# A change to a kernel

A Trainium2 kernel in raw Bass. Each change is traced through the code before it is run; then its result is given, and at the end why.

## The inputs

The reference program's inputs, by name, type and shape:

~~~text
x: float32 [6250, 128]
src: int32 [200000]
dst: int32 [200000]
edge_weight: float32 [200000]
L0_gnn_enc_w1: float32 [16, 4]
L0_gnn_enc_b1: float32 [16]
L0_gnn_enc_w2: float32 [8, 16]
L0_gnn_enc_b2: float32 [8]
L0_gnn_in_w: float32 [128, 128]
L0_gnn_in_b: float32 [128]
L0_gnn_lin_w1: float32 [128, 128]
L0_gnn_att_src1: float32 [8, 16]
L0_gnn_att_dst1: float32 [8, 16]
L0_gnn_att_edge1: float32 [8, 16]
L0_gnn_lin_edge_w1: float32 [128, 8]
L0_gnn_bias1: float32 [128]
L0_gnn_lin_w2: float32 [128, 128]
L0_gnn_att_src2: float32 [8, 16]
L0_gnn_att_dst2: float32 [8, 16]
L0_gnn_att_edge2: float32 [8, 16]
L0_gnn_lin_edge_w2: float32 [128, 8]
L0_gnn_bias2: float32 [128]
L0_gnn_g1: float32 [128]
L0_gnn_bn1: float32 [128]
L0_gnn_g2: float32 [128]
L0_gnn_bn2: float32 [128]
L0_gnn_jk_w: float32 [128, 384]
L0_gnn_jk_b: float32 [128]
L1_gnn_msg_w: float32 [256, 128]
L1_gnn_msg_b: float32 [128]
L1_gnn_msg_g: float32 [128]
L1_gnn_msg_beta: float32 [128]
L1_gnn_upd_w: float32 [256, 128]
L1_gnn_upd_b: float32 [128]
L1_gnn_upd_g: float32 [128]
L1_gnn_upd_beta: float32 [128]
L1_gnn_gate_w: float32 [128, 1]
L1_gnn_gate_b: float32 [1]
~~~

## The kernel

This version passes the check below. Parts that the changes do not touch are left out, as marked.

~~~python
import math
import concourse.bass as bass
from concourse import mybir
from contextlib import ExitStack, contextmanager
P = 128
N, E, F = 6250, 200000, 128
H, C = 8, 16
HID = 16
NB = -(-N // P)
NPAD = NB * P
LAST = N - (NB - 1) * P
TILES = -(-E // P)
G = 4
U = 4
AHEAD = 3
CH = P // H
HALF = P // 2
assert CH == G * U
SLOTS = -(-(TILES + NB - 1) // CH) * CH
# ... lines 20 to 35 left out
BIG = 1e30
EPS = 1e-5
SLOPE = 0.2
ROW1 = F + F + H + 1
ROW2 = F + H
DCOL1 = F + H + 2
AW = F + H + H + 1
REGION = -(-max(NB * ROW1, NW * WCOL) // 64) * 64
ARENA = 3 * REGION + 3480
# ... lines 45 to 47 left out
AX = mybir.AxisListType
ET = mybir.EngineType
class Relay:
    def __init__(self, sem, by=1):
        self.sem, self.by, self.n = sem, by, 0
    def after(self, *engines):
        for e in engines:
            if self.n:
                e.wait_ge(self.sem, self.n)
    def done(self, instruction):
        instruction.then_inc(self.sem, self.by)
        self.n += self.by
    def step(self, engine, emit):
        self.after(engine)
        self.done(emit())
class Build:
    def __init__(self, nc, ctx):
        self.nc, self.ctx, self.sems, self.used = nc, ctx, ctx, []
        self.pool, self.act, self.pe, self.dve, self.sp = nc.gpsimd, nc.scalar, nc.tensor, nc.vector, nc.sync
        self.arrived = [self.sem(f"rows_arrived{u}") for u in range(ROWS_MOST)]
# ... lines 68 to 70 left out
    def dram(self, name, shape, dt=fp32):
        return self.nc.dram_tensor(name, shape, dt, kind="Internal").ap()
    @contextmanager
    def phase(self):
        self.used = []
        with ExitStack() as self.sems:
            yield
            self.barrier()
            for s in self.used:
                self.pool.sem_clear(s)
        self.barrier()
    def sem(self, name):
# ... lines 83 to 85 left out
    def relay(self, name):
        return Relay(self.sem(name))
    def dmas(self, name):
        return Relay(self.sem(name), 16)
    def loop_wait(self, engine, sem, i, per, plus):
        engine.wait_ge(sem, i * per + plus)
    def barrier(self):
        self.nc.all_engine_barrier()
def table(region, width, at=0):
    return region[:, at:at + NB * width].rearrange("p (b w) -> p b w", w=width)
def rows(dram):
    return dram.rearrange("(b p) w -> p b w", p=P)
def constants(K):
    K.ident = K.sb("ident", [P, P])
    K.iota = K.sb("iota", [P, P])
    K.ones = K.sb("ones", [P, P])
    K.ident_bf = K.sb("ident_bf", [P, P], bf16)
    K.W2 = K.sb("W_node2", [P, F + 2 * H])
    K.JK = K.RA[:, 2 * NB * F:2 * NB * F + 3 * F].rearrange("p (s o) -> p s o", o=F)
    K.WM = K.sb("W_msg_upd", [P, 4, F])
# ... lines 106 to 108 left out
    K.vecs = K.sb("vectors", [P, len(names), F])
    K.vec = {n: K.vecs[:, k, :] for k, n in enumerate(names)}
    K.gate_b = K.sb("gate_b", [P, 1])
    K.Wbd = K.sb("enc_w1_diag", [4 * CH, 2, P])
    K.b1rep = K.sb("enc_b1_rep", [P, 1])
    K.Vbd = K.sb("edge_alpha_diag", [P, 2, 2, P])
    K.Vrep = K.sb("edge_alpha_rep", [P, 2, H])
    K.crow = K.sb("edge_alpha_const_row", [P, 2, H])
    K.to_right = K.sb("chunks_to_right", [P, H, CH + 1])
    K.to_left = K.sb("chunks_to_left", [P, H, CH + 1])
    K.carry = K.sb("last_chunk_to_carry", [P, H, CH + 1])
    K.SRC = K.sb("slot_src", [P, SLOTS + SRC_SPARE], i32)
    K.DL = K.sb("slot_local_dst", [P, SLOTS + SRC_SPARE], bf16)
    K.a_node = K.sb("a_src_a_dst", [P, NB, 2 * H])
    K.rows1, K.h0, K.h1 = K.dram("rows1", [NPAD, ROW1]), K.dram("h0", [NPAD, F]), K.dram("h1", [NPAD, F])
    K.rows2 = K.dram("rows2", [NPAD, ROW2])
def load(queue, relay, dst, src):
    relay.done(queue.dma_start(dst, src))
def column(vector):
    return vector.rearrange("(a f) -> a f", f=1)
def row_of(vector):
    return vector.rearrange("(a f) -> a f", a=1)
# ... lines 131 to 133 left out
        at = NB * DCOL1
        self.stage = R[:, at:at + NB * (ROW1 - F)].rearrange("p (b w) -> p b w", b=NB)
        at += NB * (ROW1 - F)
        self.h0 = table(R, F, at)
# ... lines 138 to 153 left out
        self.w1_rep = w[0:4 * CH, 830:830 + HID]
# ... lines 155 to 167 left out
        self.squares = p[:, 1300:1300 + P]
        self.minus_five = R[0:1, NB * DCOL1:NB * DCOL1 + H * P]
        assert at + 1440 <= 2 * REGION
        at = 2 * REGION + (NB + 1) * AW
# ... lines 172 to 176 left out
        self.x_T = R[:, at + 400:at + 400 + 6 * P].rearrange("p (u w) -> p u w", u=2)
# ... lines 178 to 180 left out
        self.step = R[0:1, at:at + VISITS].bitcast(i16)
# ... lines 182 to 186 left out
def prepare(K, D, edges):
    pool, pe, dve, sp, act, nc = K.pool, K.pe, K.dve, K.sp, K.act, K.nc
    T = Setup(K, edges)
    made, filled, cleared, copied_a = (K.relay(n) for n in ("const_made", "filled", "pass_cleared", "a_src_kept"))
    last_in, x_in, first_in, rows_in, rest_in = (K.dmas(n) for n in (
        "last_dst_in", "x_in", "first_weights_in", "edge_rows_kept", "weights_in"))
    block_out, block_back, keys_out, h0_out, sent, keys_first, ends_out, ends_in, links_out, wt_out = (K.dmas(n) for n in (
# ... lines 194 to 198 left out
    K.by_dst = table(K.RL, DCOL1)
    K.keys = K.dram("slot_keys", [2, (NW + 1) * CH * H * P])
    firsts, lasts = K.dram("chunk_firsts", [NW * CH + 2]), K.dram("chunk_lasts", [NW * CH + 2])
    K.links = K.dram("chunk_links", [NW, 4 * CH + 2])
    K.wt_dram = K.dram("slot_weight", [P, SLOTS])
# ... lines 204 to 206 left out
    K.slot_words, K.pair_words = slot_words[0:1, :].bitcast(i32), pair_words[0:1, :].bitcast(i32)
# ... lines 208 to 230 left out
    for to in (K.to_right, K.to_left, K.carry):
        cleared.done(pool.memset(to[:, :, :], 0.0))
    last_dst = D["dst"][0:FT * P].rearrange("(t e) -> t e", e=P)[:, P - 1:P]
    with nc.allow_non_contiguous_dma("one destination of every tile"):
        load(sp, last_in, T.lasts_i[:, 0:FT // P], last_dst[0:FT // P * P, :].rearrange("(c p) a -> p (c a)", p=P))
        load(sp, last_in, T.lasts_i[0:FT % P, FT // P:SC], last_dst[FT // P * P:FT, :])
    load_x(K, D, K.by_dst[:, :, 0:F], x_in)
    for a, flat in enumerate((D["src"], D["dst"], D["edge_weight"].bitcast(i32))):
        load(sp, rows_in, edge_rows[0:TILES - 1, a, :], flat[0:full].rearrange("(t e) -> t e", e=P))
        load(sp, rows_in, edge_rows[TILES - 1:TILES, a, 0:E - full], flat[full:E].rearrange("(t e) -> t e", t=1))
# ... lines 241 to 248 stand in the diff
    load(act, first_in, T.encb2, column(D["L0_gnn_enc_b2"]))
    load(act, first_in, K.vec["L0_gnn_in_b"], row_of(D["L0_gnn_in_b"]).broadcast_to([P, F]))
# ... lines 251 to 256 stand in the diff
    first_in.after(dve, pe)
    fold_attention(K, T, fold, 0, T.W1)
    last_in.after(dve)
    filled.after(dve)
    blocks_of_slots(K, T, place)
# ... lines 262 to 270 left out
        erows.done(pool.indirect_dma_start(out=T.erow_flat[:, c, :], out_offset=None,
                                           in_=edge_rows.rearrange("t a e -> t (a e)"),
                                           in_offset=bass.IndirectOffsetOnAxis(ap=T.tile_i[:, c:c + 1], axis=0)))
    K.arrived_before[ROWS_MOST - 1] += erows.n
    x_in.after(pe, act)
    filled.after(pe)
    fold.after(pe)
# ... lines 278 to 292 stand in the diff
    copied_a.done(pool.tensor_copy(K.a_node[:, :, 0:H], T.stage[:, :, F:F + H]))
    erows.after(act, dve, pe)
    multiplied.after(act)
    srcs.done(act.activation(T.srcf, T.erow[:, :, 0, :].bitcast(i32), ACT.Copy))
    turned = K.relay("slots_turned")
# ... lines 298 to 311 left out
    with nc.allow_non_contiguous_dma("both ends of every chunk, once"):
        for of, k, e in ((firsts, 0, 0), (lasts, 1, P - 1)):
            lanes = T.dstf[k * HALF:(k + 1) * HALF, :, e:e + 1]
            load(sp, ends_out, of[1:1 + whole * HALF].rearrange("(c m a) -> m c a", m=HALF, a=1), lanes[:, 0:whole, :])
            load(sp, ends_out, column(of[1 + whole * HALF:1 + whole * HALF + left]), lanes[0:left, whole, :])
            for k1 in range(2):
                load(sp, ends_out, of[1 + (NW - 1) * CH:1 + NW * CH].rearrange("(m k a) -> m k a", k=2, a=1)[:, k1, :],
# ... lines 319 to 325 stand in the diff
    srcs.after(pe)
    slot_columns(K, turned, wts, T.WT, T.erow[:, :, 2, :], act, 8)
    h0_out.after(sp)
    wts.after(sp)
    load(sp, wt_out, K.wt_dram, T.WT)
# ... lines 331 to 333 left out
    cleared.after(dve)
    place.after(pe)
    fold_rest(K, T, fold)
    ends_in.after(dve)
    h0_out.after(dve)
# ... lines 339 to 345 stand in the diff
    for relay in (made, filled, cleared, fold, place, srcs, words, wts, turned, evacuated, copied, squared, multiplied, copied_a,
                  links_out, wt_out, sent, h0_out, keys_first):
        relay.after(pe, act, dve, sp)
def attention_weights(K, T, D, queue, relay, l, W):
    load(queue, relay, W[:, 0:F], D[f"L0_gnn_lin_w{l}_T"])
    load(queue, relay, T.lin[:, l - 1, :], D[f"L0_gnn_lin_w{l}"])
    load(queue, relay, T.edge[:, l - 1, :], D[f"L0_gnn_lin_edge_w{l}"])
    for k, what in enumerate(("src", "dst", "edge")):
        load(queue, relay, T.att_col[:, 3 * (l - 1) + k:3 * (l - 1) + k + 1],
             D[f"L0_gnn_att_{what}{l}"].rearrange("h (c a) -> (h c) a", a=1))
def keep_keys(K, T, relay, c):
    sp, whole = K.sp, SLOTS // P
# ... lines 358 to 370 left out
def blocks_of_slots(K, T, place):
# ... lines 372 to 380 left out
    for c in range(SC):
        place.step(dve, lambda: dve.tensor_scalar(T.junk, T.thresh, T.sidx[:, c:c + 1], 0.0, ALU.is_le, ALU.add,
                                                  accum_out=T.blk[:, c:c + 1]))
# ... lines 384 to 388 left out
def node_rows(K, T, sent, h0_out):
    pe, act, dve, sp = K.pe, K.act, K.dve, K.sp
    turned, copied, multiplied, evacuated, squared = (K.relay("nodes_" + x) for x in (
        "turned", "copied", "multiplied", "evacuated", "squared"))
    groups = [range(b, min(b + 3, NB)) for b in range(0, NB, 3)]
    def turn(g):
        n = len(groups[g])
        if g >= 2:
            pe.wait_ge(copied.sem, g - 1)
# ... lines 398 to 400 left out
        act.wait_ge(turned.sem, g + 1)
        if g >= 2:
            act.wait_ge(multiplied.sem, g - 1)
        copied.done(act.activation(T.x_T[:, g % 2, 0:n * P], K.ps[:, g % 2, 0:n * P], ACT.Copy))
    turn(0)
    for g, blocks in enumerate(groups):
        if g + 1 < len(groups):
            turn(g + 1)
        n, b0 = len(blocks), blocks[0]
        out = K.ps[:, 2 + 3 * (g % 2):2 + 3 * (g % 2) + n, 0:F + 2 * H + F]
        pe.wait_ge(copied.sem, g + 1)
        if g >= 2:
            pe.wait_ge(evacuated.sem, g - 1)
        for j in range(n):
            last = pe.matmul(out[:, j, :], T.x_T[:, g % 2, j * P:(j + 1) * P], T.W1, start=True, stop=True)
        multiplied.done(last)
        for b in blocks:
            squared.step(act, lambda: act.activation(T.squares, K.by_dst[:, b, 0:F], ACT.Square,
                                                     accum_out=T.stage[:, b, F + H:F + H + 1]))
# ... lines 420 to 426 stand in the diff
        evacuated.done(dve.tensor_tensor(T.h0[:, b0:b0 + n, :], out[:, :, F + 2 * H:],
                                         K.vec["L0_gnn_in_b"].unsqueeze(1).broadcast_to([P, n, F]), ALU.add))
        if g % 4 == 3 or g == len(groups) - 1:
            a, z = groups[g // 4 * 4][0], blocks[-1] + 1
            evacuated.after(sp)
# ... lines 432 to 462 left out
    pe, dve, ps = K.pe, K.dve, K.ps
# ... lines 464 to 478 left out
def fold_rest(K, T, fold):
    pe, dve, ps = K.pe, K.dve, K.ps
# ... lines 481 to 500 left out
    fold.done(dve.tensor_reduce(means[:, 4:5], K.vec["L1_gnn_msg_b"], AX.X, ALU.add))
    fold.done(dve.tensor_reduce(means[:, 5:6], K.vec["L1_gnn_upd_b"], AX.X, ALU.add))
# ... lines 503 to 512 left out
    for l in (0, 1):
        for q in (0, 1):
            half = K.Vbd[:, l, q, q * (P // 2):(q + 1) * (P // 2)].rearrange("p (d h) -> p d h", h=H)
# ... lines 516 to 518 left out
    dve, sp = K.dve, K.sp
    s = K.relay("links_steps")
    w1 = CH + 1
    k0, after, lasts, previous = (T.ends[:, k, :] for k in range(4))
    goes, goes_on, whole, both = (T.ends[:, k, :] for k in range(4, 8))
# ... lines 524 to 537 left out
def project(K, name, sources, width, evacuate):
    pe, act, dve = K.pe, K.act, K.dve
    transposed, copied = K.relay(name + "_transposed"), K.relay(name + "_copied")
    multiplied, evacuated = K.relay(name + "_multiplied"), K.relay(name + "_evacuated")
    units = [(b, k) for b in range(NB) for k in range(len(sources))]
    def transpose(q):
        b, k = units[q]
        if q >= 2:
            pe.wait_ge(copied.sem, q - 1)
        transposed.done(pe.transpose(K.ps[:, q % 2, 0:P], sources[k][0][:, b, :], K.ident[:, :]))
        act.wait_ge(transposed.sem, q + 1)
        if q >= 2:
            act.wait_ge(multiplied.sem, q - 1)
        copied.done(act.activation(K.xT[:, q % 2, :], K.ps[:, q % 2, 0:P], ACT.Copy))
    transpose(0)
    for q, (b, k) in enumerate(units):
        if q + 1 < len(units):
            transpose(q + 1)
        pe.wait_ge(copied.sem, q + 1)
        if k == 0 and b >= 2:
            pe.wait_ge(evacuated.sem, b - 1)
        multiplied.done(pe.matmul(K.ps[:, 2 + b % 2, 0:width], K.xT[:, q % 2, :], sources[k][1],
                                  start=k == 0, stop=k == len(sources) - 1))
        if k == len(sources) - 1:
            dve.wait_ge(multiplied.sem, q + 1)
            evacuated.done(evacuate(b, K.ps[:, 2 + b % 2, 0:width]))
def load_x(K, D, out, relay):
    cut = (NB - 1) * P
    relay.done(K.sp.dma_start(out[:, 0:NB - 1, :], D["x"][0:cut, :].rearrange("(b p) w -> p b w", p=P)))
    relay.done(K.sp.dma_start(out[0:LAST, NB - 1, :], D["x"][cut:N, :]))
class Event:
    def __init__(self, K, name):
        self.K, self.sems = K, [K.sem(f"{name}{u}") for u in range(U)]
        for sem in self.sems:
            K.dve.sem_inc(sem, 1)
# ... lines 573 to 578 left out
        self.K, self.sems, self.each, self.before = K, sems, 16 * each, before
# ... lines 580 to 589 left out
        self.K, self.source, self.buffer, self.freed = K, source, buffer, freed
# ... lines 591 to 594 left out
        K, pool = self.K, self.K.pool
# ... lines 596 to 603 left out
    def __init__(self, K, name, onehot, onehotT, psT, used, weighted=None, scattered=None):
        self.K, self.onehot, self.onehotT, self.psT = K, onehot, onehotT, psT
        self.used, self.weighted, self.scattered = used, weighted, scattered
        self.made, self.transposed, self.out = (Event(K, f"{name}_onehot_{x}") for x in ("made", "transposed", "transposed_out"))
        self.weights_in = Event(K, name + "_onehot_weighted") if weighted is not None else None
    def make(self, i, v):
        K, dve = self.K, self.K.dve
# ... lines 611 to 617 left out
        K, act = self.K, self.K.act
# ... lines 619 to 624 left out
    def transpose(self, i, v):
        K, pe, act = self.K, self.K.pe, self.K.act
        self.made.wait(pe, i, v)
        self.out.wait(pe, i, v - 1)
        for j in range(G):
            last = pe.transpose(self.psT[v % 2][:, j, :], self.onehot[:, v % U, j, :], K.ident_bf[:, :])
        last.then_inc(self.transposed.at(v), 1)
        self.transposed.wait(act, i, v)
        self.used.wait(act, i, v - U)
        act.activation(self.onehotT[:, v % U, :, :], self.psT[v % 2], ACT.Copy).then_inc(self.out.at(v), 1)
# ... lines 635 to 646 left out
    _, values = K.nc.values_load_multi_w_load_instructions(words[0:1, first:first + count], engines=[kind],
                                                           skip_runtime_bounds_check_because=WITHIN)
# ... lines 649 to 655 left out
        self.K, self.spans = K, [list(s) for s in spans]
# ... lines 657 to 674 left out
        self.K, self.first = K, first
        self.row = ROW1 if first else ROW2
        self.dcol, self.d0 = (DCOL1, F) if first else (H, 0)
        self.xs0, self.as0 = (F, 2 * F) if first else (0, F)
        self.rows = 5 if first else 20
        acc0 = 2 * REGION
        spans = [(NB * DCOL1 if first else 0, acc0), (acc0 + (NB + 1) * AW, ARENA)]
        small = Arena(K, [ARENA - 1568, ARENA])
# ... lines 683 to 693 left out
        self.acc = K.RF[:, 0:(NB + 1) * AW].rearrange("p (b w) -> p b w", w=AW)
        K.acc = self.acc[:, 0:NB, :]
        self.rowbuf = A.take(self.rows, G, self.row)
        self.xs = A.take(16, G, F) if first else None
# ... lines 698 to 705 left out
        self.raw, self.L, self.T = A.take(WCOL), A.take(WCOL), A.take(WCOL)
# ... lines 707 to 714 left out
        ps = K.ps
# ... lines 716 to 726 left out
        self.made, self.transposed, self.turned, self.selected = event("made"), event("transposed"), event("turned"), event("selected")
        self.consumed, self.xs_copied, self.cast, self.columns = event("consumed"), event("xs_copied"), event("cast"), event("columns")
        self.weighted, self.scattered, self.added, self.rescaled = event("weighted"), event("scattered"), event("added"), event("rescaled")
# ... lines 730 to 733 left out
        self.lowered, self.topped, self.expd, self.refd = event("lowered"), event("topped"), event("expd"), event("refd")
# ... lines 735 to 738 left out
        self.kept = [K.sem(f"{n}edge2_kept{u}") for u in range(2)]
        self.each = 48 if first else 64
        self.before = list(K.arrived_before)
# ... lines 742 to 760 left out
    pool, K = E.K.pool, E.K
# ... lines 762 to 774 left out
    sp, K = E.K.sp, E.K
# ... lines 776 to 956 left out
def edge_act_softmax(E, z, p):
# ... lines 958 to 963 left out
    if p == 1 and E.first:
        act.wait_ge(E.hid, z + 1)
        for q in range(2):
            last = act.activation(E.hidden[:, q, 0:w], E.s1[:, q * WCOL:q * WCOL + w], ACT.Relu,
                                  bias=K.b1rep[:, 0:1], accum_out=K.hidden_sums[:, q, z:z + 1])
        last.then_inc(E.hid_out, 1)
    if p == 2 and E.first:
# ... lines 971 to 975 left out
        act.activation(E.e2[:, b, 0:w], E.s0[:, 0:w], ACT.Copy).then_inc(E.e2_out, 1)
    if p == 3:
# ... lines 978 to 980 left out
        act.activation(E.spread, breaks.unsqueeze(2).broadcast_to([1, 2, H, CH + 1]), ACT.Copy).then_inc(E.spread_out, 1)
    if p == 5:
        act.wait_ge(E.lowered, z + 1)
        act.activation(E.L[:, 0:w], E.L[:, 0:w], ACT.Exp).then_inc(E.expd, 1)
# ... lines 985 to 991 left out
    if p == 7 and z:
        act.wait_ge(E.diffed, z)
        act.activation(E.f, E.f, ACT.Exp).then_inc(E.f_out, 1)
def edge_dve(E):
    dve, K = E.K.dve, E.K
    for t in range(-3, VISITS + 18):
# ... lines 998 to 1000 left out
        if 0 <= u < VISITS:
            z, q = u // SPAN, u % SPAN
            w = E.w_ps[:, 0:slots_each(z) * P].rearrange("p (s h) -> p s h", h=H)[:, q * G:q * G + G, :]
            if E.first:
                dve.wait_ge(E.xs_copied, u + 1)
                xs = E.xs[:, u % 16, :, :]
            else:
                xs = E.rowbuf[:, u % E.rows, :, 0:F]
            dve.wait_ge(E.w_in, z + 1)
            at_least(dve, E.scattered, 2 * (u - 1))
            by_head = lambda x: x.rearrange("p g (h c) -> p g h c", c=C)
# ... lines 1012 to 1015 left out
        if 0 <= v < VISITS:
            at_least(dve, E.cast, v - ONEHOTS + 1)
            dve.tensor_tensor(E.onehot[:, v % ONEHOTS, :, :], E.iota.unsqueeze(1).broadcast_to([P, G, P]),
                              K.DL[:, v * G:v * G + G].unsqueeze(2).broadcast_to([P, G, P]), ALU.is_equal
                              ).then_inc(E.made, 1)
# ... lines 1021 to 1051 left out
def edge_rescale(E, u, block):
    dve, z = E.K.dve, u // SPAN
    dve.wait_ge(E.rescale_mm, z)
    dve.wait_ge(E.added, 2 * u)
    row = E.acc[:, bass.ds(block, 1), :].rearrange("p b w -> p (b w)")
    message = row[:, 0:F].rearrange("p (h c) -> p h c", c=C)
    dve.scalar_tensor_tensor(message, E.s1[:, 0:H].unsqueeze(2).broadcast_to([P, H, C]), 1.0, message, ALU.add, ALU.mult)
    dve.scalar_tensor_tensor(row[:, F:F + H], E.s1[:, 0:H], 1.0, row[:, F:F + H], ALU.add, ALU.mult).then_inc(E.rescaled, 1)
    dve.wait_ge(E.rescaled, z)
def edge_add(E, u, k, block):
# ... lines 1062 to 1064 left out
    row = E.acc[:, bass.ds(block, 2), :].rearrange("p b w -> p (b w)")
    dve.tensor_tensor(row, row, E.psB(k), ALU.add).then_inc(E.added, 1)
def edge_dve_softmax(E, z, p):
# ... lines 1068 to 1072 left out
    if p == 2:
# ... lines 1074 to 1077 left out
        dve.tensor_scalar(in_first, keys, keys[:, 0:1], -BIG, ALU.not_equal, ALU.mult).then_inc(E.marked, 1)
        dve.tensor_scalar(in_last, keys, keys[:, w - 1:w], -BIG, ALU.not_equal, ALU.mult).then_inc(E.marked, 1)
        dve.wait_ge(E.marked, 4 * z + 1)
        dve.tensor_scalar(starts[:, 1:w], ends[:, 0:w - 1], -BIG, None, ALU.mult).then_inc(E.marked, 1)
    if p == 3:
# ... lines 1083 to 1090 left out
        dve.scalar_tensor_tensor(L, raw, SLOPE, raw, ALU.mult, ALU.max).then_inc(E.leaked, 1)
        dve.wait_ge(E.leaked, z + 1)
        dve.tensor_tensor_scan(out=M, data0=starts, data1=L, initial=-BIG, op0=ALU.add, op1=ALU.max).then_inc(E.scanned, 1)
# ... lines 1094 to 1096 left out
    if p == 4:
# ... lines 1098 to 1101 left out
        dve.tensor_tensor_scan(out=flat(E.chain), data0=flat(E.spread), data1=E.s1[0:1, 0:2 * H * (CH + 1)],
                               initial=-BIG, op0=ALU.add, op1=ALU.max).then_inc(E.chained, 1)
        dve.wait_ge(E.chained, z + 1)
        got = E.chain[:, :, :, 0:CH].rearrange("a q h c -> a q c h")
# ... lines 1106 to 1109 left out
    if p == 5:
# ... lines 1111 to 1118 left out
        dve.tensor_tensor(L, L, M, ALU.subtract).then_inc(E.lowered, 1)
        at_least(dve, E.wt, z)
        dve.tensor_tensor(T, M, ends, ALU.mult).then_inc(E.topped, 1)
    if p == 7 and z:
        dve.wait_ge(E.refd, z)
        at_least(dve, E.rescale_mm, z - 1)
        dve.tensor_tensor(E.f, E.link[:, 0, 0, :], E.s1[0:1, 0:H], ALU.subtract).then_inc(E.diffed, 1)
# ... lines 1126 to 1142 left out
    edge_side_loads(E)
    edge_pe(E)
    edge_act(E)
    edge_dve(E)
def first_pass(K, D):
    E = Pass(K, 1)
# ... lines 1149 to 1155 stand in the diff
class Adder:
    def __init__(self, K, name, acc, psum, scattered, parts, span=1):
        self.K, self.acc, self.psum, self.scattered, self.parts, self.span = K, acc, psum, scattered, parts, span
        self.added = [Event(K, f"{name}_added{j}_") for j in range(parts)]
    def emit(self, i, v, j, block):
        dve = self.K.dve
        if j == 0:
            self.scattered.wait(dve, i, v)
        self.added[j - 1].wait(dve, i, v if j else v - 1)
        row = self.acc[:, bass.ds(block, self.span), :].rearrange("p b w -> p (b w)")
        dve.tensor_tensor(row, row, self.psum(v, j), ALU.add).then_inc(self.added[j].at(v), 1)
class Sheet:
# ... lines 1168 to 1171 left out
    def after(self, *engines):
        for r in [self.s] + self.runs:
            r.after(*engines)
    def step(self, engine, emit):
        self.after(engine)
        self.s.done(emit())
# ... lines 1178 to 1182 left out
    def tt(self, out, a, b, op):
        self.each(self.K.dve, lambda e, o, x, y: e.tensor_tensor(o, x, y, op), out, a, b,
                  last=self.K.pool if op in (ALU.add, ALU.subtract, ALU.mult) else None)
    def ts(self, out, a, x, y, op0, op1=None):
        self.each(self.K.dve, lambda e, o, i: e.tensor_scalar(o, i, x, y, op0, op1) if op1 is not None
                  else e.tensor_scalar(o, i, x, None, op0), out, a)
    def stt(self, out, a, x, b, op0, op1):
        self.each(self.K.dve, lambda e, o, i, y: e.scalar_tensor_tensor(o, i, x, y, op0, op1), out, a, b)
    def sum(self, out, a):
        self.each(self.K.dve, lambda e, o, i: e.tensor_reduce(o, i, AX.X, ALU.add), out, a)
    def copy(self, out, a):
        self.each(self.K.dve, lambda e, o, i: e.tensor_copy(o, i), out, a)
    def act(self, out, a, func, **kw):
        self.each(self.K.act, lambda e, o, i: e.activation(o, i, func, **kw), out, a)
    def reciprocal(self, out, a):
        self.each(self.K.dve, lambda e, o, i: e.reciprocal(o, i), out, a)
# ... lines 1199 to 1212 left out
    def layernorm(self, x, tmp, small, g=None, b=None):
        self.center(x, small)
        self.scale_rows(x, tmp, small, g, b)
def wide(small):
    return small.unsqueeze(2).broadcast_to([P, NB, F])
def by_column(vector):
# ... lines 1219 to 1299 stand in the diff
    dve, sp = K.dve, K.sp
    K.x1, K.prow = K.dram("x1", [NPAD, F]), K.dram("msg_rows", [NPAD, 3 * F], bf16)
    h0, h1 = table(K.RA, F), table(K.RA, F, NB * F)
    h2, x1 = table(K.RL, F), table(K.RL, F, NB * F)
    xin, tmp = table(K.RF, F), table(K.RF, F, NB * F)
    row = K.node_small[:, 0, :]
# ... lines 1306 to 1308 left out
    K.barrier()
    S.tt(x1, x1, by_column(K.vec["L0_gnn_jk_b"]), ALU.add)
    S.layernorm(x1, tmp, row)
    K.barrier()
    d.done(sp.dma_start(rows(K.x1), x1))
    pt, qt = table(K.RA, F), table(K.RL, F)
    def evacuate(b, ps):
        dve.tensor_copy(pt[:, b, :], ps[:, 0:F])
        return dve.tensor_tensor(qt[:, b, :], ps[:, F:2 * F], K.vec["L1_gnn_msg_b"], ALU.add)
    project(K, "msg", [(x1, K.WM[:, 0:2, :].rearrange("p s o -> p (s o)"))], 2 * F, evacuate)
    K.barrier()
# ... lines 1320 to 1328 left out
    K.barrier()
def message_pass(K):
# ... lines 1331 to 1337 left out
    squares = K.RL[:, 9300:9300 + U * G].rearrange("p (u g) -> p u g", u=U)
    rstd = K.RL[:, 9400:9400 + U * G].rearrange("p (u g) -> p u g", u=U)
# ... lines 1340 to 1342 left out
    summed, squared, rooted, inverted, scaled, ready, scattered = (
        Event(K, "message_" + x) for x in ("summed", "squared", "rooted", "inverted", "scaled", "ready", "scattered"))
    gather = Gather(K, "message", K.prow, rowbuf, [summed], 2)
    ones = OneHots(K, "message", onehot, onehotT, psT, summed, onehotW, scattered)
# ... lines 1347 to 1358 left out
    K.barrier()
    def sums(i, v, blocks):
        b = v % U
        gather.emit(i, v)
        ones.out.wait(pe, i, v)
# ... lines 1364 to 1371 left out
        last.then_inc(summed.at(v), 1)
        summed.wait(act, i, v)
# ... lines 1374 to 1376 left out
        last.then_inc(squared.at(v), 1)
        squared.wait(act, i, v)
        act.activation(rstd[:, b, :], squares[:, b, :], ACT.Sqrt, bias=eps, scale=1.0 / F).then_inc(rooted.at(v), 1)
    def scales(i, v, between):
        b = v % U
        rooted.wait(dve, i, v)
        dve.reciprocal(rstd[:, b, :], rstd[:, b, :]).then_inc(inverted.at(v), 1)
# ... lines 1384 to 1408 left out
    for i in range(TURNS):
        for v in range(U):
# ... lines 1411 to 1419 left out
            ones.weights_in.wait(pe, i, v)
            adder.added[-1].wait(pe, i, v - 1)
# ... lines 1422 to 1428 left out
def update(K, D, out):
    dve, sp, pe, pool = K.dve, K.sp, K.pe, K.pool
    acc = K.acc
    x1, msg = table(K.RA, F), table(K.RA, F, NB * F)
    new, tmp = table(K.RL, F), table(K.RL, F, NB * F)
    S, d = Sheet(K, "update"), K.dmas("update_dma")
    row, gate = K.node_small[:, 0, :], K.node_small[:, 1, :]
# ... lines 1436 to 1447 left out
    K.barrier()
# ... lines 1449 to 1464 left out
def graph_layers(nc, D, out):
    with ExitStack() as ctx:
# ... lines 1467 to 1470 left out
        K.ps = ctx.enter_context(nc.psum_tensor("psum", [P, 8, 512], fp32))
# ... lines 1472 to 1476 left out
        K.hidden_mean = K.sb("hidden_mean", [P, P])
        K.loop_edge = K.sb("loop_edge", [P, 2, H])
        K.edge2 = K.dram("edge_alpha2", [NW, P, WCOL])
        def run(stage, *args):
            with K.phase():
# ... lines 1482 to 1490 stand in the diff
def kernel(**inputs):
    import numpy as _np
    import concourse.bacc as _bacc
    from concourse import mybir as _mybir
    from concourse.bass_utils import run_bass_kernel_spmd as _run
# ... lines 1496 to 1501 left out
    arrays, D = {}, {}
    for name, a in given.items():
# ... lines 1504 to 1507 left out
        D[name] = nc.dram_tensor("in_" + name, a.shape, _mybir.dt.from_np(a.dtype), kind="ExternalInput").ap()
# ... lines 1509 to 1512 left out
~~~

## The check

Each version is built for the chip and then run in the instruction-level simulator with its race detector on. The run must end, and the outputs must be finite and agree with the reference within bounds. A version can fail by a data race, a semaphore race, a deadlock, NaN or inf, wrong values, a read of memory that it has not written, or a refusal by the build. The simulator fills memory that was never written with NaN and refuses most reads of bytes that still belong to an earlier tile.

## Change 1, to the kernel above

~~~diff
--- before.py
+++ after.py
@@ -241,8 +241,10 @@
     if E - full < P:
         load(sp, rows_in, edge_rows[TILES - 1:TILES, :, E - full:P], T.pad[0:1, :, E - full:P])
     load(sp, rows_in, edge_rows[TILES:EROWS, :, :], T.pad[1:EROWS - TILES + 1, :, :])
-    load(sp, sent, K.rows1[N:NPAD, 0:F], K.by_dst[LAST:P, NB - 1, 0:F])
-    load(sp, sent, K.rows1[0:N, 0:F], D["x"])
+    for c in range(CH):
+        load(sp, rest_in, T.w1_rep[4 * c:4 * c + 4, :], D["L0_gnn_enc_w1_T"])
+    for c in range(CH // 2):
+        load(sp, rest_in, K.b1rep[HID * c:HID * c + HID, :], column(D["L0_gnn_enc_b1"]))
     attention_weights(K, T, D, act, first_in, 1, T.W1)
     load(act, first_in, T.W1[:, F + 2 * H:], D["L0_gnn_in_w_T"])
     load(act, first_in, T.encw2, D["L0_gnn_enc_w2"])
@@ -251,6 +253,13 @@
     load(act, keys_first, row_of(K.keys[0, NW * CH * H * P:NW * CH * H * P + H * P]), T.minus_five)
     load(act, keys_first, row_of(lasts[0:1]), T.minus_five[:, 0:1])
     load(act, keys_first, row_of(firsts[NW * CH + 1:]), T.minus_five[:, 0:1])
+    for n in ("L0_gnn_bias1", "L1_gnn_msg_b", "L1_gnn_upd_b"):
+        load(act, first_in if n == "L0_gnn_bias1" else rest_in, K.vec[n], row_of(D[n]).broadcast_to([P, F]))
+    load(act, rest_in, K.WM[:, 0:2, :], D["L1_gnn_msg_w"].rearrange("(s f) o -> f s o", s=2))
+    load(act, rest_in, K.WM[:, 2:4, :], D["L1_gnn_upd_w"].rearrange("(s f) o -> f s o", s=2))
+    attention_weights(K, T, D, act, rest_in, 2, K.W2)
+    load(act, sent, K.rows1[N:NPAD, 0:F], K.by_dst[LAST:P, NB - 1, 0:F])
+    load(act, sent, K.rows1[0:N, 0:F], D["x"])
     made.after(dve, pe)
     fold.done(dve.tensor_copy(K.ident_bf[:, :], K.ident[:, :]))
     fold.done(dve.tensor_reduce(T.group, K.ident[:, :].rearrange("p (h c) -> p h c", c=C), AX.X, ALU.add))
@@ -278,15 +287,6 @@
     keys_first.after(dve, act)
     evacuated, copied, squared, multiplied = node_rows(K, T, sent, h0_out)
     rows_in.after(act)
-    attention_weights(K, T, D, sp, rest_in, 2, K.W2)
-    for c in range(CH):
-        load(sp, rest_in, T.w1_rep[4 * c:4 * c + 4, :], D["L0_gnn_enc_w1_T"])
-    load(sp, rest_in, K.WM[:, 0:2, :], D["L1_gnn_msg_w"].rearrange("(s f) o -> f s o", s=2))
-    load(sp, rest_in, K.WM[:, 2:4, :], D["L1_gnn_upd_w"].rearrange("(s f) o -> f s o", s=2))
-    for n in ("L1_gnn_msg_b", "L1_gnn_upd_b"):
-        load(sp, rest_in, K.vec[n], row_of(D[n]).broadcast_to([P, F]))
-    for c in range(CH // 2):
-        load(sp, rest_in, K.b1rep[HID * c:HID * c + HID, :], column(D["L0_gnn_enc_b1"]))
     evacuated.after(pe, pool)
     copied.after(pe)
     squared.after(pool)
@@ -319,7 +319,6 @@
                      T.dstf[k1 * HALF + left:k1 * HALF + left + singles // 2, whole, e:e + 1])
     keep_keys(K, T, keys_first, 0)
     ends_out.after(sp)
-    keys_first.after(sp)
     Q = NW * CH
     for k, of in enumerate((firsts[1:Q + 1], firsts[2:Q + 2], lasts[1:Q + 1], lasts[0:Q])):
         load(sp, ends_in, T.ends[:, k, :], of.rearrange("(z c) -> z c", c=CH))
@@ -339,7 +338,7 @@
     wts.after(dve)
     chunk_links(K, T, links_out)
     for n in K.vec:
-        if n not in ("L0_gnn_in_b", "L1_gnn_msg_b", "L1_gnn_upd_b"):
+        if n not in ("L0_gnn_in_b", "L0_gnn_bias1", "L1_gnn_msg_b", "L1_gnn_upd_b"):
             load(sp, rest_in, K.vec[n], row_of(D[n]).broadcast_to([P, F]))
     load(sp, rest_in, K.gate_b[:, :], row_of(D["L1_gnn_gate_b"]).broadcast_to([P, 1]))
     edges.keys_rest, edges.rest_in, edges.setup = keys_out, rest_in, T
@@ -420,7 +419,9 @@
         squared.step(act, lambda: act.activation(K.by_dst[:, b0:b0 + n, F + H:F + H + 1], T.stage[:, b0:b0 + n, F + H:F + H + 1],
                                                  ACT.Copy))
         dve.wait_ge(multiplied.sem, g + 1)
-        dve.tensor_copy(T.stage[:, b0:b0 + n, 0:F + H], out[:, :, 0:F + H])
+        dve.tensor_tensor(T.stage[:, b0:b0 + n, 0:F], out[:, :, 0:F], K.vec["L0_gnn_bias1"].unsqueeze(1).broadcast_to([P, n, F]),
+                          ALU.add)
+        dve.tensor_copy(T.stage[:, b0:b0 + n, F:F + H], out[:, :, F:F + H])
         const = K.crow[:, 0, :].unsqueeze(1).broadcast_to([P, n, H])
         dve.tensor_tensor(K.by_dst[:, b0:b0 + n, F:F + H], out[:, :, F + H:F + 2 * H], const, ALU.add)
         dve.tensor_tensor(K.a_node[:, b0:b0 + n, H:2 * H], out[:, :, F + H:F + 2 * H], const, ALU.add)
@@ -1149,7 +1150,9 @@
     clear_first(E)
     prepare(K, D, E)
     edge_pass(E)
-def second_pass(K):
+def second_pass(K, D):
+    rstd, mean = attend(K, 1, D)
+    second_rows(K, rstd, mean)
     E = Pass(K, 2)
     clear_first(E)
     edge_pass(E)
@@ -1219,81 +1222,168 @@
     return vector.unsqueeze(1).broadcast_to([P, NB, F])
 def heads(x):
     return x.unsqueeze(3).broadcast_to([P, NB, H, C])
-def attention_out(K, layer, D):
-    dve, act, sp, pe, pool = K.dve, K.act, K.sp, K.pe, K.pool
-    S, d = Sheet(K, f"attend{layer}"), K.dmas(f"attend{layer}_dma")
-    acc = K.acc
-    xs, out = table(K.RA, F), table(K.RL, F)
-    res, tmp = table(K.RA, F, NB * F), table(K.RL, F, NB * F)
-    small = K.RF[:, NB * AW:NB * AW + 6 * NB * H].rearrange("p (k b h) -> p k b h", k=6, h=H)
-    self_logit, m_edge, m_all, w_edge, w_self, den = (small[:, k, :, :] for k in range(6))
-    row = K.node_small[:, 0, :]
+CHUNK = 4
+CHUNKS = [(b, min(b + CHUNK, NB)) for b in range(0, NB, CHUNK)]
+LOADS = [(b, min(b + 4 * CHUNK, NB)) for b in range(0, NB, 4 * CHUNK)]
+def loop_edges(K, s):
+    dve, act, pe, hs = K.dve, K.act, K.pe, K.hidden_total
+    s.step(dve, lambda: dve.tensor_reduce(hs[:, 0:2], K.hidden_sums[:, :, :], AX.X, ALU.add))
+    s.step(act, lambda: act.activation(hs[:, 2:3], K.b1rep[:, 0:1], ACT.Relu))
+    s.step(dve, lambda: dve.tensor_scalar(hs[:, 2:3], hs[:, 2:3], -float(SLOTS * P - E) / CH, None, ALU.mult))
+    s.step(dve, lambda: dve.tensor_scalar(hs[:, 3:4], hs[:, 0:1], hs[:, 1:2], None, ALU.add))
+    s.step(dve, lambda: dve.tensor_scalar(hs[:, 3:4], hs[:, 3:4], hs[:, 2:3], hs[:, 2:3], ALU.add, ALU.add))
+    s.step(dve, lambda: dve.tensor_scalar(hs[:, 3:4], hs[:, 3:4], 1.0 / E, None, ALU.mult))
+    s.step(dve, lambda: dve.tensor_copy(K.hidden_mean[:, :], hs[:, 3:4].broadcast_to([P, P])))
+    s.step(pe, lambda: pe.matmul(K.ps[:, 0, 0:2 * H], K.hidden_mean[:, :],
+                                 K.Vrep[:, :, :].rearrange("p l h -> p (l h)"), start=True, stop=True))
+    s.step(dve, lambda: dve.tensor_copy(K.loop_edge[:, :, :], K.ps[:, 0, 0:2 * H].rearrange("p (l h) -> p l h", h=H)))
+    s.done(dve.tensor_copy(K.count[:, :], K.acc[:, :, AW - 1]))
+def edge_and_self(K, layer, s, small):
+    dve, act, acc = K.dve, K.act, K.acc
+    self_logit, m_edge, m_all, w_edge, w_self, den = small
+    none = K.node_small[:, 1, :]
+    loop_edge = K.loop_edge[:, layer - 1, :].unsqueeze(1).broadcast_to([P, NB, H])
+    s.done(dve.tensor_tensor(self_logit, K.a_node[:, :, 0:H], K.a_node[:, :, H:2 * H], ALU.add))
+    s.step(dve, lambda: dve.tensor_scalar(none, K.count[:, :], 0.5, -BIG, ALU.is_lt, ALU.mult))
+    s.done(dve.tensor_tensor(self_logit, self_logit, loop_edge, ALU.add))
+    s.step(dve, lambda: dve.tensor_tensor(m_edge, acc[:, :, F + H:F + 2 * H], none.unsqueeze(2).broadcast_to([P, NB, H]), ALU.add))
+    s.done(dve.scalar_tensor_tensor(self_logit, self_logit, SLOPE, self_logit, ALU.mult, ALU.max))
+    s.step(dve, lambda: dve.tensor_tensor(m_all, m_edge, self_logit, ALU.max))
+    s.step(dve, lambda: dve.tensor_tensor(w_edge, m_edge, m_all, ALU.subtract))
+    s.step(act, lambda: act.activation(w_edge, w_edge, ACT.Exp))
+    s.done(dve.tensor_tensor(w_self, self_logit, m_all, ALU.subtract))
+    s.step(act, lambda: act.activation(w_self, w_self, ACT.Exp))
+    s.step(dve, lambda: dve.tensor_tensor(den, acc[:, :, F:F + H], w_edge, ALU.mult))
+    s.step(dve, lambda: dve.tensor_tensor(den, den, w_self, ALU.add))
+    s.step(dve, lambda: dve.tensor_scalar(den, den, 1e-16, None, ALU.add))
+    s.step(dve, lambda: dve.reciprocal(den, den))
+    s.step(dve, lambda: dve.tensor_tensor(w_edge, w_edge, den, ALU.mult))
+    s.done(dve.tensor_tensor(w_self, w_self, den, ALU.mult))
+def attend(K, layer, D):
+    dve, act, sp = K.dve, K.act, K.sp
+    acc, n = K.acc, f"attend{layer}_"
+    xs, res = table(K.RA, F), table(K.RA, F, NB * F)
+    out, tmp = table(K.RL, F), table(K.RL, F, NB * F)
+    at = (NB + 1) * AW
+    small = [K.RF[:, at + k * NB * H:at + (k + 1) * NB * H].rearrange("p (b h) -> p b h", h=H) for k in range(6)]
+    sums, minus_mean, squares, rstd = (K.RF[:, at + 6 * NB * H + k * NB:at + 6 * NB * H + (k + 1) * NB] for k in range(4))
+    s, parts_in = K.relay(n + "small"), [K.dmas(f"{n}part_in{k}") for k in range(len(LOADS))]
+    weighed, summed, expd, elu, moved, centred, squared = (K.relay(n + x) for x in (
+        "weighed", "summed", "expd", "elu", "added", "centred", "squared"))
+    for (a, z), part_in in zip(LOADS, parts_in):
+        load(sp, part_in, xs[:, a:z, :], rows(K.rows1)[:, a:z, F:2 * F] if layer == 1 else rows(K.rows2)[:, a:z, 0:F])
+        load(sp, part_in, res[:, a:z, :], rows(K.h0 if layer == 1 else K.h1)[:, a:z, :])
     if layer == 1:
-        d.done(sp.dma_start(xs, rows(K.rows1)[:, :, F:2 * F]))
-        d.done(sp.dma_start(res, rows(K.h0)))
-        hs = K.hidden_total
-        S.step(dve, lambda: dve.tensor_reduce(hs[:, 0:2], K.hidden_sums[:, :, :], AX.X, ALU.add))
-        S.step(act, lambda: act.activation(hs[:, 2:3], K.b1rep[:, 0:1], ACT.Relu))
-        S.step(dve, lambda: dve.tensor_scalar(hs[:, 2:3], hs[:, 2:3], -float(SLOTS * P - E) / CH, None, ALU.mult))
-        S.step(dve, lambda: dve.tensor_scalar(hs[:, 3:4], hs[:, 0:1], hs[:, 1:2], None, ALU.add))
-        S.step(dve, lambda: dve.tensor_scalar(hs[:, 3:4], hs[:, 3:4], hs[:, 2:3], hs[:, 2:3], ALU.add, ALU.add))
-        S.step(dve, lambda: dve.tensor_scalar(hs[:, 3:4], hs[:, 3:4], 1.0 / E, None, ALU.mult))
-        S.step(dve, lambda: dve.tensor_copy(K.hidden_mean[:, :], hs[:, 3:4].broadcast_to([P, P])))
-        S.step(pe, lambda: pe.matmul(K.ps[:, 0, 0:2 * H], K.hidden_mean[:, :],
-                                     K.Vrep[:, :, :].rearrange("p l h -> p (l h)"), start=True, stop=True))
-        S.step(dve, lambda: dve.tensor_copy(K.loop_edge[:, :, :], K.ps[:, 0, 0:2 * H].rearrange("p (l h) -> p l h", h=H)))
-        S.copy(K.count[:, :], acc[:, :, AW - 1])
-    else:
-        d.done(sp.dma_start(xs, rows(K.rows2)[:, :, 0:F]))
-        d.done(sp.dma_start(res, rows(K.h1)))
-    S.tt(self_logit, K.a_node[:, :, 0:H], K.a_node[:, :, H:2 * H], ALU.add)
-    S.tt(self_logit, self_logit, K.loop_edge[:, layer - 1, :].unsqueeze(1).broadcast_to([P, NB, H]), ALU.add)
-    S.stt(self_logit, self_logit, SLOPE, self_logit, ALU.mult, ALU.max)
-    none = K.node_small[:, 1, :]
-    S.ts(none, K.count[:, :], 0.5, -BIG, ALU.is_lt, ALU.mult)
-    S.tt(m_edge, acc[:, :, F + H:F + 2 * H], none.unsqueeze(2).broadcast_to([P, NB, H]), ALU.add)
-    S.tt(m_all, m_edge, self_logit, ALU.max)
-    S.tt(w_edge, m_edge, m_all, ALU.subtract)
-    S.act(w_edge, w_edge, ACT.Exp)
-    S.tt(w_self, self_logit, m_all, ALU.subtract)
-    S.act(w_self, w_self, ACT.Exp)
-    S.tt(den, acc[:, :, F:F + H], w_edge, ALU.mult)
-    S.tt(den, den, w_self, ALU.add)
-    S.ts(den, den, 1e-16, None, ALU.add)
-    S.reciprocal(den, den)
-    S.tt(w_edge, w_edge, den, ALU.mult)
-    S.tt(w_self, w_self, den, ALU.mult)
+        loop_edges(K, s)
+    edge_and_self(K, layer, s, small)
+    s.after(dve)
+    w_edge, w_self = small[3], small[4]
     by_head = lambda t: t.rearrange("p b (h c) -> p b h c", c=C)
-    S.tt(by_head(out), by_head(acc[:, :, 0:F]), heads(w_edge), ALU.mult)
-    d.after(dve, pool)
-    S.tt(by_head(xs), by_head(xs), heads(w_self), ALU.mult)
-    S.tt(out, out, xs, ALU.add)
-    if layer == 2:
-        x = table(K.RF, F)
-        S.step(pool, lambda: pool.memset(x[:, NB - 1, :], 0.0))
-        S.after(sp)
-        d.done(sp.dma_start(xs, rows(K.h0)))
-        d.done(sp.dma_start(K.JK, D["L0_gnn_jk_w_T"].rearrange("(s f) o -> f s o", s=3)))
-        load_x(K, D, x, d)
-    S.tt(out, out, by_column(K.vec[f"L0_gnn_bias{layer}"]), ALU.add)
-    S.act(tmp, out, ACT.Relu, scale=-1.0)
-    S.act(tmp, tmp, ACT.Exp, scale=-1.0)
-    S.act(out, out, ACT.Relu)
-    S.stt(out, tmp, -1.0, out, ALU.add, ALU.add)
-    S.tt(out, out, res, ALU.add)
-    S.layernorm(out, tmp, row, K.vec[f"L0_gnn_g{layer}"], K.vec[f"L0_gnn_bn{layer}"])
-    K.barrier()
-    if layer == 1:
-        d.done(sp.dma_start(rows(K.h1), out))
-        stage = table(K.RF, ROW2)
-        def evacuate(b, ps):
-            dve.tensor_copy(stage[:, b, :], ps[:, 0:ROW2])
-            dve.tensor_copy(K.a_node[:, b, 0:H], ps[:, F:F + H])
-            return dve.tensor_tensor(K.a_node[:, b, H:2 * H], ps[:, F + H:F + 2 * H], K.crow[:, 1, :], ALU.add)
-        project(K, "second", [(out, K.W2[:, :])], F + 2 * H, evacuate)
-        K.barrier()
-        d.done(sp.dma_start(rows(K.rows2), stage))
-        d.after(sp, pool)
+    wide_head = lambda t, a, z: t[:, a:z, :].unsqueeze(3).broadcast_to([P, z - a, H, C])
+    for step in range(len(CHUNKS) + 1):
+        if step < len(CHUNKS):
+            a, z = CHUNKS[step]
+            weighed.done(dve.tensor_tensor(by_head(out[:, a:z, :]), by_head(acc[:, a:z, 0:F]), wide_head(w_edge, a, z), ALU.mult))
+            parts_in[step // 4].after(dve)
+            weighed.done(dve.tensor_tensor(by_head(xs[:, a:z, :]), by_head(xs[:, a:z, :]), wide_head(w_self, a, z), ALU.mult))
+            weighed.after(dve)
+            summed.done(dve.tensor_tensor(out[:, a:z, :], out[:, a:z, :], xs[:, a:z, :], ALU.add))
+            summed.after(act)
+            expd.done(act.activation(tmp[:, a:z, :], out[:, a:z, :], ACT.Relu, scale=-1.0))
+            expd.step(act, lambda: act.activation(tmp[:, a:z, :], tmp[:, a:z, :], ACT.Exp, scale=-1.0))
+        if step:
+            a, z = CHUNKS[step - 1]
+            dve.wait_ge(expd.sem, 2 * step)
+            elu.done(dve.scalar_tensor_tensor(out[:, a:z, :], tmp[:, a:z, :], -1.0, out[:, a:z, :], ALU.add, ALU.max))
+            elu.after(dve)
+            for b in range(a, z):
+                moved.done(dve.tensor_tensor_reduce(out=out[:, b, :], in0=out[:, b, :], in1=res[:, b, :], scale=1.0, scalar=0.0,
+                                                    op0=ALU.add, op1=ALU.add, accum_out=sums[:, b:b + 1]))
+            moved.after(dve)
+            centred.done(dve.tensor_scalar(minus_mean[:, a:z], sums[:, a:z], -1.0 / F, None, ALU.mult))
+            centred.after(act)
+            for b in range(a, z):
+                squared.done(act.activation(tmp[:, b, :], out[:, b, :], ACT.Square, bias=minus_mean[:, b:b + 1],
+                                            accum_out=squares[:, b:b + 1]))
+    squared.after(dve)
+    s.step(dve, lambda: dve.tensor_scalar(squares, squares, 1.0 / F, EPS, ALU.mult, ALU.add))
+    s.step(act, lambda: act.activation(squares, squares, ACT.Sqrt))
+    s.step(dve, lambda: dve.reciprocal(rstd, squares))
+    s.after(dve, sp, K.pe)
+    return rstd, minus_mean
+def normalise(K, x, a, z, minus_mean, rstd, g, b, half, normed):
+    dve = K.dve
+    for k in range(a, z):
+        half.done(dve.scalar_tensor_tensor(x[:, k, :], x[:, k, :], minus_mean[:, k:k + 1], g, ALU.add, ALU.mult))
+    half.after(dve)
+    for k in range(a, z):
+        normed.done(dve.scalar_tensor_tensor(x[:, k, :], x[:, k, :], rstd[:, k:k + 1], b, ALU.mult, ALU.add))
+def second_rows(K, rstd, minus_mean):
+    pe, act, dve, sp, pool = K.pe, K.act, K.dve, K.sp, K.pool
+    h1, stage = table(K.RL, F), table(K.RF, ROW2)
+    x_T = K.RA[:, NB * F:NB * F + 2 * CHUNK * P].rearrange("p (u w) -> p u w", u=2)
+    out_at = []
+    half, normed, turned, copied, multiplied, out_rows, out_nodes = (K.relay("second_" + x) for x in (
+        "half", "normed", "turned", "copied", "multiplied", "rows_out", "nodes_out"))
+    kept, sent = K.dmas("h1_kept"), K.dmas("rows2_kept")
+    bias = K.vec["L0_gnn_bias2"][0:1, :]
+    for step in range(len(CHUNKS) + 1):
+        if step < len(CHUNKS):
+            a, z = CHUNKS[step]
+            w = (z - a) * P
+            normalise(K, h1, a, z, minus_mean, rstd, K.vec["L0_gnn_g1"], K.vec["L0_gnn_bn1"], half, normed)
+            normed.after(pe)
+            if step >= 2:
+                pe.wait_ge(copied.sem, step - 1)
+            for b in range(a, z):
+                last = pe.transpose(K.ps[:, step % 2, (b - a) * P:(b - a + 1) * P], h1[:, b, :], K.ident[:, :])
+            turned.done(last)
+            turned.after(act)
+            if step >= 2:
+                act.wait_ge(multiplied.sem, step - 1)
+            copied.done(act.activation(x_T[:, step % 2, 0:w], K.ps[:, step % 2, 0:w], ACT.Copy))
+        if step:
+            c = step - 1
+            a, z = CHUNKS[c]
+            bank = 2 + 2 * (c % 2)
+            pe.wait_ge(copied.sem, c + 1)
+            if c >= 2:
+                pe.wait_ge(out_rows.sem, out_at[c - 2][0])
+                pe.wait_ge(out_nodes.sem, out_at[c - 2][1])
+            for j in range(z - a):
+                to = K.ps[:, bank + j // 2, j % 2 * 144:j % 2 * 144 + 144]
+                pe.matmul(to, x_T[:, c % 2, j * P:(j + 1) * P], K.W2[:, :], start=True, stop=False, skip_group_check=True)
+                last = pe.matmul(to[:, 0:F], K.ones[0:1, :], bias, start=False, stop=True, skip_group_check=True)
+            multiplied.done(last)
+            multiplied.after(act, dve)
+            for j in range(0, z - a, 2):
+                n, b = min(2, z - a - j), a + j
+                got = K.ps[:, bank + j // 2, 0:n * 144].rearrange("p (n w) -> p n w", n=n)
+                out_rows.done(act.activation(stage[:, b:b + n, :], got[:, :, 0:ROW2], ACT.Copy))
+                out_nodes.done(dve.tensor_copy(K.a_node[:, b:b + n, 0:H], got[:, :, F:F + H]))
+                out_nodes.done(dve.tensor_tensor(K.a_node[:, b:b + n, H:2 * H], got[:, :, F + H:F + 2 * H],
+                                                 K.crow[:, 1, :].unsqueeze(1).broadcast_to([P, n, H]), ALU.add))
+            out_at.append((out_rows.n, out_nodes.n))
+            if c % 4 == 3 or c == len(CHUNKS) - 1:
+                a = CHUNKS[c // 4 * 4][0]
+                out_rows.after(sp)
+                load(sp, sent, rows(K.rows2)[:, a:z, :], stage[:, a:z, :])
+    normed.after(sp)
+    load(sp, kept, rows(K.h1), h1)
+    for relay in (half, normed, turned, copied, multiplied, out_rows, out_nodes, kept, sent):
+        relay.after(pool, dve, act, pe, sp)
+def second_nodes(K, D):
+    dve, sp, pool = K.dve, K.sp, K.pool
+    rstd, minus_mean = attend(K, 2, D)
+    h2, h0, x = table(K.RL, F), table(K.RA, F), table(K.RF, F)
+    half, normed, made, d = K.relay("h2_half"), K.relay("h2_normed"), K.relay("x_padded"), K.dmas("jump_loads")
+    load(sp, d, h0, rows(K.h0))
+    load(sp, d, K.JK, D["L0_gnn_jk_w_T"].rearrange("(s f) o -> f s o", s=3))
+    for a, z in CHUNKS:
+        normalise(K, h2, a, z, minus_mean, rstd, K.vec["L0_gnn_g2"], K.vec["L0_gnn_bn2"], half, normed)
+    made.done(dve.memset(x[:, NB - 1, :], 0.0))
+    made.after(sp)
+    load_x(K, D, x, d)
     d.after(sp)
     K.barrier()
 def jump(K):
@@ -1482,9 +1572,8 @@
                 stage(K, *args)
         constants(K)
         run(first_pass, D)
-        run(attention_out, 1, D)
-        run(second_pass)
-        run(attention_out, 2, D)
+        run(second_pass, D)
+        run(second_nodes, D)
         run(jump)
         run(message_pass)
         run(update, D, out)
~~~

### Trace

1. Hunks in order.
- 241: SP drops the two `sent` loads into `K.rows1[.., 0:F]` and takes the `w1_rep` and `b1rep` loads on `rest_in`.
- 251: ACT issues `L0_gnn_bias1` on `first_in`, the other vectors, `WM` and `W2` on `rest_in`, and the two `sent` loads.
- 278: the old SP `rest_in` loads go.
- 319: `keys_first.after(sp)` is removed before the `ends_in` loads of `firsts` and `lasts`.
- 339: `bias1` leaves the late vector loop.
- 420: the copy into `T.stage` becomes an add of `bias1` plus a copy.
- 1149: `second_pass` runs `attend` and `second_rows` before `Pass(K, 2)`.
- 1219: new `loop_edges`, `edge_and_self`, `attend`, `normalise`, `second_rows` (PSUM banks 0 to 5) and `second_nodes`.
- 1482: the phase list changes.

2. The moved pad load reads `K.by_dst[LAST:P, NB - 1, 0:F]`, with NB = 49 and LAST = 106, so partitions 106 to 127 of block 48. `load_x` writes only `out[0:LAST, NB - 1, :]`. The writer of the pad rows lies in lines 208 to 230, left out. The load used to sit on SP; it now sits on ACT, where no printed `filled.after(act)` precedes it, and the printed waits are `filled.after(dve)` and `filled.after(pe)`. Whether ACT waits earlier is not printed, so this stays an open suspicion.

3. The removed `keys_first.after(sp)`. ACT writes `lasts[0:1]` and `firsts[NW * CH + 1:]` on `keys_first`. SP reads `lasts[0:Q]` and `firsts[2:Q + 2]`, which cover both words. Does another chain order them? `keys_first.after(dve, act)` precedes `node_rows`, and there SP runs `evacuated.after(sp)` on DVE instructions issued after that wait. SP reaches the `ends_in` loads later in program order. The chain closes it. `keep_keys(K, T, keys_first, 0)` adds more to the relay, in lines left out, and the final loop still waits on `keys_first`.

4. `bias1` arrives on `first_in`, issued before `first_in.after(dve, pe)`, so DVE waits for the full count. In `node_rows` the add writes `stage[.., 0:F]` and the copy writes `F:F + H`, which are disjoint. `bias1` lands on the projected rows that attention weights; the weights sum to one, so the bias carries through. The logits come from separate columns of `W1`. The values hold.

5. `loop_edges` ends with `s.done(dve.tensor_copy(K.count...))`. `edge_and_self` begins with an `s.done` writing `self_logit`, and then `s.step` waits for the full count before reading `K.count`. Call the `self_logit` write n+1. The `none` step waits for n+1 and gives n+2. The `loop_edge` add has no wait of its own, but DVE has already waited for n+1. The `m_edge` step waits for n+3, which also covers the leaky step's input. The `m_all` step waits for all of them.

6. `s.step(act, Exp w_edge)` is followed by `s.done(dve.tensor_tensor(w_self, ...))` on the same semaphore `s`. Let the count after the `w_edge` subtract be k. ACT waits for k and increments to give k+1. DVE issues the `w_self` subtract with no wait on ACT's increment, so the two increments are unordered between engines. The next wait is ACT's `>= k+2`, which needs both increments, and DVE's `den` step waits for k+3. No wait stands at k+1, so no wait can be met by the wrong increment. The data reads of `w_self` (`m_all`, `self_logit`) were waited for at the `w_edge` step. This closes.

7. The `attend` loop has 13 chunks; the last is (48, 49). LOADS are (0,16), (16,32), (32,48), (48,49), and `step // 4` gives 0 to 3, matching. Each part has its own semaphore at 32. At step 1 DVE waits for `expd >= 2`, which is chunk 0's Relu and Exp; at step 13 it waits for 26, the total. The Relu of step 1 increments without a wait on `expd`, but `expd.step` before it waited only for 1. Values 1 and 2 come from one FIFO engine. `max(exp(min(x,0)) - 1, x)` is ELU for both signs. The `Square` write to `tmp[:, b]` follows `centred`, which follows `elu`. The small area ends at 50·145 + 2352 + 196 = 9798 words, inside REGION = 13056 (49·265 rounded up to 64).

8. In `second_rows`, `stage` spans 49·136 = 6664 words of RF, below `rstd` near word 9749. It overwrites `acc`, whose last DVE reads precede `squared`, and ACT writes it only after `multiplied`. `x_T` lies over `res`, whose reads precede `centred`. The transposes alternate banks 0 and 1 with `copied >= step - 1`. Bank 0 was read by DVE in `loop_edges`, and PE waits on `s.after(dve, sp, K.pe)`.

9. Accumulation flags. In bank 2, j = 0 writes columns 0 to 143 with `start=True` and adds the bias to columns 0 to 127. Then j = 1 starts at column 144, which clears the bank's bits but not its data, after group 0 is complete. The Trainium skill, "PSUM — Partial Sum Buffer", states that `first_mm` clears bits only. The sums are right.

10. The evacuation. `multiplied.after(act, dve)` releases both engines on the same count. For c = 0, j = 0, `got` is bank 2, columns 0 to 287. ACT runs `act.activation(stage[:, b:b + n, :], got[:, :, 0:ROW2], ACT.Copy)`. DVE runs `dve.tensor_copy(K.a_node[...], got[:, :, F:F + H])` and the `tensor_tensor` on `got[:, :, F + H:F + 2 * H]`. Both read bank 2 on all four quadrants. Is either ordered after the other? DVE waits on neither `out_rows` nor anything ACT increments later, and ACT does not wait on `out_nodes`. Those semaphores are awaited only by PE two chunks on and by SP. The Trainium skill, "PSUM — Partial Sum Buffer", states that two engines on one bank and quadrant collide, ScalarE read against VectorE read included, even on disjoint columns. The old `evacuate` used DVE alone. Bank 3 at j = 2, banks 4 and 5 at c = 1, and bank 2 at c = 12 all repeat the pair. The conflict is unordered on every schedule.

11. `second_nodes` reloads `h0` over `xs` after `s.after(sp)`. The memset of `x[:, 48]` lies over `acc`, which was read earlier on DVE, and `made.after(sp)` precedes `load_x`. `K.JK` sits at RA word 12544, past `res`. `bias2` is folded into `rows2` in the same way as in step 4.

12. Forecast. The open pad read of step 2 would come first in time, but its deciding lines are left out, and it would also be a data race. The certain fault in the printed lines is the ACT and DVE read of PSUM bank 2 in `second_rows` at c = 0, with nothing ordering the two engines. The version should fail as a PSUM bank conflict.

Verdict before the run: it fails with a data race (chance of passing: 17 in 100).

### Result

The version failed with a data race.

~~~text
PsumBankConflict: PSUM bank conflict (core 0): Activation READ(psum) and the earlier DVE READ(psum) both use PSUM bank 2, partitions 0-31, and nothing orders them: the earlier instruction is DVE instruction #7356 and engine Activation is only synchronized with DVE instructions through #7354.
Prior Instruction I-71759 : DVE TensorTensor out=[dt.float32@a_src_a_dst_set+8:[[784, 128], [16, 2], [1, 8]]] in=[dt.float32@psum_set+1160:[[4096, 128], [144, 2], [1, 8]], dt.float32@edge_alpha_const_row_set+8:[[16, 128], [0, 2], [1, 8]]] op=AluOpType.add  update:S[second_nodes_out]++1
Current Instruction I-71757 : ACT Activation wait:S[second_multiplied]>=1 out=[dt.float32@arena_set+26112:[[42648, 128], [1, 272]]] in=[dt.float32@psum_set+1024:[[4096, 128], [144, 2], [1, 136]], 0, 1, 0] func=ActivationFunctionType.Copy  update:S[second_rows_out]++1
~~~

## Trying a fix

Step 10 found this: DVE #7356 reads bank 2 at word 1160 (1024 + F + H), Activation I-71757 at word 1024, waiting only on `second_multiplied` >= 1; Activation knows DVE only through #7354. DVE must wait for `out_rows` before its two reads, for every pair.

~~~diff
--- before.py
+++ after.py
@@ -1361,4 +1361,5 @@
                 got = K.ps[:, bank + j // 2, 0:n * 144].rearrange("p (n w) -> p n w", n=n)
                 out_rows.done(act.activation(stage[:, b:b + n, :], got[:, :, 0:ROW2], ACT.Copy))
+                out_rows.after(dve)
                 out_nodes.done(dve.tensor_copy(K.a_node[:, b:b + n, 0:H], got[:, :, F:F + H]))
                 out_nodes.done(dve.tensor_tensor(K.a_node[:, b:b + n, H:2 * H], got[:, :, F + H:F + 2 * H],
~~~

ACT now reads each bank first and DVE follows. Two chunks later PE waits for `out_rows` and `out_nodes`, so ACT's next read of the bank comes after DVE's. ACT's own waits need only DVE work issued earlier, so no cycle forms, and later `out_rows` increments follow the counted ones on ACT. The risk is a second fault in the rest of `second_rows`, pass 2 or `second_nodes`, which the stopped run never reached. Chance of passing: 82 in 100.

The patched version passed the check.

The run confirms that one wait cures the fault: for each pair DVE now reads the bank after ACT. The two engines no longer overlap on a pair's bank, though ACT may still read the next one. Of "DVE must wait for `out_rows`": ACT waiting for `out_nodes` would also order the reads. The rest of the change passed with it, no hunk tested alone; the patched version was not run on a chip.

## Why change 1 failed

The rule that decides comes from the Trainium skill, "PSUM — Partial Sum Buffer", as step 10 states it. Before the change `project` kept the engines on separate banks: ACT read the transposes in banks 0 and 1, and DVE alone read the products in banks 2 and 3. A chip would be harmed where the reads overlap (not run): that page reports status 1004 and mostly wrong data for colliding readers.

The trace in hindsight. Step 10 decided it. Three details of the trace are false, though none changes a conclusion. Step 2 gives `filled.after(dve)` and `filled.after(pe)` as the printed waits on `filled`, but the closing loop of `prepare` also waits for it, on every engine in its list, ACT included; that comes after the pad load and so does not order it. Step 10 says that `out_rows` and `out_nodes` are awaited only by PE and SP, but the closing `relay.after(pool, dve, act, pe, sp)` awaits both on every engine, too late to order the reads. Step 7 derives REGION = 13056 from 49·265 rounded up to 64, but 49·265 = 12985 rounds up to 12992. The value 13056 itself agrees with the message (26112 = 2·13056 and 42648 = 3·13056 + 3480), so it must come from the other term of the `max`, `NW * WCOL`, whose values are left out. Step 2 rested on left-out lines for the writer of the pad rows, and step 3 partly on the left-out `keep_keys`. The patched version keeps the pad load on ACT and still leaves out `keys_first.after(sp)`, so neither is a fault under the check. That pass also supports the conclusions of steps 4 to 8 and 11 in the simulator, but not on the chip.

To carry over. When a change splits the evacuation of a matmul result between ScalarE and VectorE, list the PSUM bank each one reads. Where both engines read one bank and quadrant, a wait or a chain of waits must order one read after the other, even on disjoint columns, and a shared wait on the matmul does not give that order.
